# A change to a kernel

A Trainium2 kernel in raw Bass. Each change is traced through the code before it is run; then its result is given, and at the end why.

## The inputs

From the reference program:

~~~python
kernel_name = 'mk_prb_d2_jaxref_r8_587b2d'
~~~

The reference program's inputs, by name, type and shape:

~~~text
L0_attn_query: float32 [4, 1024, 128]
L0_attn_key: float32 [4, 256, 128]
L0_attn_value: float32 [4, 256, 128]
L0_attn_in_proj_weight: float32 [384, 128]
L0_attn_out_proj_weight: float32 [128, 128]
L0_ffn_w_gate: float32 [352, 128]
L0_ffn_w_up: float32 [352, 128]
L0_ffn_w_down: float32 [128, 352]
L1_attn_Wq: float32 [128, 128]
L1_attn_Wk: float32 [128, 128]
L1_attn_Wv: float32 [128, 128]
L1_attn_Wo: float32 [128, 128]
L1_attn_bo: float32 [128]
L1_attn_Wconv: float32 [128, 128, 3]
L1_ffn_gate_w: float32 [128, 8]
L1_ffn_bias: float32 [8]
L1_ffn_up_w: float32 [8, 128, 512]
L1_ffn_up_b: float32 [8, 512]
L1_ffn_down_w: float32 [8, 512, 128]
L1_ffn_down_b: float32 [8, 128]
L1_ffn_sw_up: float32 [128, 512]
L1_ffn_sb_up: float32 [512]
L1_ffn_sw_down: float32 [512, 128]
L1_ffn_sb_down: float32 [128]
~~~

## The kernel

This version passes the check below. Parts that the changes do not touch are left out, as marked.

~~~python
from contextlib import ExitStack
import concourse.bass as bass
from concourse import mybir
ALU = mybir.AluOpType
ACT = mybir.ActivationFunctionType
F32 = mybir.dt.float32
BF16 = mybir.dt.bfloat16
F32R = mybir.dt.float32r
I32 = mybir.dt.int32
U32 = mybir.dt.uint32
AX = mybir.AxisListType
P = 128
B, T, E = 4, 1024, 128
H, D = 16, 8
TILES = B * T // P
CHUNK = 512
CHUNKS = B * T // CHUNK
CT = CHUNK // P
INNER = 352
FPB = 16
STRIDE = 3
KEYS1 = 1 + (T - STRIDE) // STRIDE + 1
EXPERTS, HID = 8, 512
HT = HID // P
GH = 4
GROUPS = H // GH
PARTS = 3
PROWS = 6 * D
# ... lines 29 to 41 stand in the diff
COLUMN_US, LOAD_US, PASS_US, LANE_US, REDUCE_US, EXP_US, EXP_COLUMN_US, TAIL_US, STORE_US, LOADED_US = (
    0.00042, 0.105, 0.07, 0.00104, 0.165, 0.17, 0.00083, 1.1, 2.2, 9.0)
AHEAD = (0.35, 0.6)
RING = 4
BANKS = 3
BANK_USES = ("fill", "turn_max", "turn_out")
COUNTS = {
    "project": """
        xn_ready xq_steps xn_turned xnt_copied q_projected k_projected v_projected xq_turned xqt_copied
# ... lines 51 to 54 left out
    "attention": """
        banks_filled banks_read split_steps maxima_stored scores_t_ready
        exp_done unseen_zeroed pv_done v_staged o_copied inverse_done""",
    "between": """
        o_turned ot_copied projected x_added stats_done moment_steps root_steps xn_ready xn_turned xnt_copied
# ... lines 60 to 70 left out
SLOT_TILES = (B * T * TOPK - EXPERTS) // CHUNK + EXPERTS
# ... lines 72 to 78 left out
BATCH_CUTS = CUTS // (B - 1)
# ... lines 80 to 83 left out
def prime(eng, semaphores):
    for semaphore in semaphores.values():
        eng.sem_inc(semaphore, START)
def wait_apart(eng, semaphore, value, passed):
    eng.wait_ge(semaphore, value)
    eng.sem_inc(passed, 1)
def fp4_scales(eng, x, amax, scale, inverse, step, base, scale_free=None):
# ... lines 91 to 100 left out
def fp4_round(eng, x, v, m, inverse, step, base):
    wide = [x.shape[0], x.shape[1], FPB]
    eng.tensor_tensor(v, x, inverse.unsqueeze(2).broadcast_to(wide), ALU.mult).then_inc(step, 1)
# ... lines 104 to 123 left out
def split_parts(pool, x, rest, parts, step, base, passed):
    pool.tensor_scalar(parts[:, 0, :], x, 1.0, 0.0, ALU.mult, ALU.add).then_inc(step, 1)
    pool.wait_ge(step, base + 1)
    pool.tensor_tensor(rest, x, parts[:, 0, :], ALU.subtract).then_inc(step, 1)
    wait_apart(pool, step, base + 2, passed)
    pool.tensor_scalar(parts[:, 1, :], rest, 1.0, 0.0, ALU.mult, ALU.add).then_inc(step, 1)
    pool.wait_ge(step, base + 3)
    pool.tensor_tensor(parts[:, 2, :], rest, parts[:, 1, :], ALU.subtract).then_inc(step, 1)
ROW_PARTS = ((0, 3), (3, 2), (5, 1))
Q_ORDER, K_ORDER = range(PARTS), range(PARTS - 1, -1, -1)
LOADS = 4 * len(ROW_PARTS)
# ... lines 135 to 139 left out
def load_operands(sp, sb, dram, layer, keys, b, g, halves=range(2)):
    loaded = sb["loaded"][g]
    for odd in halves:
        r0 = PROWS * odd
        for product, n in ROW_PARTS:
            rows = slice(r0 + product * D, r0 + (product + n) * D)
            src = dram[f"q{layer}"][2 * g + odd, 0:n, :, :, bass.ds(b * T, T)].rearrange("n d a t -> (n d) a t")
            sp.dma_start(sb["qp"][g][rows, odd:GH:2, 0:T], src).then_inc(loaded, 16)
            src = dram[f"k{layer}"][2 * g + odd, PARTS - n:PARTS, :, :, bass.ds(b * keys, keys)].rearrange("n d a t -> (n d) a t")
            sp.dma_start(sb["kp"][g][rows, :, 0:keys], src).then_inc(loaded, 16)
def qk_parts(sb):
    spare = sb["o"][:, :, :].rearrange("p a e -> p (a e)").bitcast(BF16)
    each = PARTS * CHUNK
    return [[spare[:, (2 * par + i) * each:(2 * par + i + 1) * each].rearrange("p (r t) -> p r t", r=PARTS)
             for i in range(2)] for par in range(2)]
def store_qk(sp, sb, dram, n, par):
    s = sb["counts"]["project"]
    for i, (where, rows, stored) in enumerate((("q0", Q_ORDER, "q_stored"), ("k0", K_ORDER, "k_stored"))):
# ... lines 158 to 160 left out
def first_projection(nc, io, sb, dram):
    with ExitStack() as ctx:
        def tmp(name, shape, dt=F32):
            return ctx.enter_context(nc.sbuf_tensor(name, shape, dt))
        def sem(name):
            return ctx.enter_context(nc.semaphore(name))
        def bank(name):
            return ctx.enter_context(nc.psum_tensor(name, [P, 512], F32))
# ... lines 169 to 174 left out
        xv, xm, xq = (tmp(n, [P, CHUNK]) for n in ("n_v", "n_m", "n_xq"))
        am, sc, inv = (tmp(n, [P, NB]) for n in ("n_am", "n_sc", "n_inv"))
        xnt = tmp("n_xnt", [P, CHUNK])
        parts = qk_parts(sb)
        p_xn, p_xq, p_v, p_w = bank("n_pxn"), bank("n_pxq"), bank("n_pv"), bank("n_pw")
        p_qk = [[bank(f"n_p{name}{par}") for name in "qk"] for par in range(2)]
        w_zero, w_in, x_in, qkv_in = sem("w_zero"), sem("w_in"), [sem(f"x_in{b}") for b in range(B)], sem("qkv_in")
        stats_done, moment_steps, root_steps = sem("stats_done"), sem("moment_steps"), sem("root_steps")
# ... lines 183 to 189 stand in the diff
        REST = INNER - FULL
        BT = T // P
        s = sb["counts"]["project"]
        blocks = lambda a: a[:, :].rearrange("p (a b) -> p a b", b=FPB)
        X = sb["x"]
        block = ctx.enter_context(nc.Block())
        @block.sync
        def _(sp):
            x_view = io["x"].rearrange("b (g p) e -> p (b g) e", p=P)
            for b in range(B):
# ... lines 200 to 211 left out
            for n in range(CHUNKS - 1):
                store_qk(sp, sb, dram, n, n % 2)
        @block.gpsimd
        def _(pool):
            def root(b):
                tiles = slice(b * BT, (b + 1) * BT)
                pool.wait_ge(moment_steps, 6 * (b + 1))
                pool.tensor_scalar(var[:, tiles], var[:, tiles], 1.0, EPS, ALU.mult, ALU.add).then_inc(root_steps, 1)
                pool.wait_ge(root_steps, 2 * b + 1)
                pool.tensor_tensor(sb["rstd"][:, tiles], var[:, tiles], sb["minus_half"][:, tiles], ALU.pow)\
                    .then_inc(root_steps, 1)
            def draw_after():
                row0 = KROWS + PARTS
                pool.memset(after_k[:, :], 0.0).then_inc(drawn, 1)
                pool.memset(after_q[:, :], -2.0 ** (EQUAL - KEY0 + JUMP)).then_inc(drawn, 1)
                pool.wait_ge(drawn, 2)
                pool.affine_select(out=after_q[:, :], in_=after_q[:, :], compare_op=ALU.is_ge, fill=0.0,
                                   base=-STEP * row0 - 1, pattern=[[-1, P]], channel_multiplier=STEP).then_inc(drawn, 1)
                pool.wait_ge(drawn, 3)
                for d in range(STEP):
                    pool.affine_select(out=after_k[:, :], in_=after_k[:, :], compare_op=ALU.not_equal,
                                       fill=2.0 ** (KEY0 + JUMP * d), base=STEP * row0 - d, pattern=[[1, P]],
                                       channel_multiplier=-STEP).then_inc(drawn, 1)
                    pool.affine_select(out=after_q[:, :], in_=after_q[:, :], compare_op=ALU.not_equal,
                                       fill=-2.0 ** (EQUAL - KEY0 - JUMP * d) if d < STEP - 1 else 0.0,
# ... lines 237 to 251 stand in the diff
            pool.memset(sb["minus_half"][:, :], -0.5).then_inc(built, 1)
            pool.memset(sb["minus_magic"][:, :], -MAGIC).then_inc(built, 1)
            pool.wait_ge(built, 5)
            for name, one in squares:
                pool.affine_select(out=sb[name][:, :], in_=sb[name][:, :], compare_op=ALU.not_equal, fill=one,
                                   base=0, pattern=[[-1, P]], channel_multiplier=1).then_inc(shaped, 1)
            pool.wait_ge(shaped, SQUARE)
# ... lines 259 to 265 stand in the diff
            pool.memset(sb["empty_row"][:, :], 0.0).then_inc(built, 1)
            for n in range(2):
                pool.memset(sb["vh"][n][:, :, :, :], 0.0).then_inc(built, 1)
            pool.iota(sb["iota8i"][:, :], [[1, EXPERTS]], base=0, channel_multiplier=0).then_inc(built, 1)
# ... lines 270 to 279 stand in the diff
            pool.tensor_copy(sb["firsts"][:, :], sb["firsts_i"][:, :]).then_inc(shaped, 1)
            pool.memset(sb["empty_row"][:, E:E + 1].bitcast(I32), NOWHERE).then_inc(shaped, 1)
            pool.affine_select(out=sb["earlier"][:, :], in_=sb["earlier"][:, :], compare_op=ALU.is_ge, fill=0.0,
                               base=-1, pattern=[[1, P]], channel_multiplier=-1).then_inc(shaped, 1)
            pool.affine_select(out=sb["upto"][:, :, :], in_=sb["upto"][:, :, :], compare_op=ALU.is_ge, fill=0.0,
                               base=0, pattern=[[1, EXPERTS], [-1, EXPERTS]], channel_multiplier=0).then_inc(shaped, 1)
            pool.wait_ge(shaped, SHAPED)
            for b in (2, 3):
                root(b)
            draw_after()
        @block.vector
        def _(dve):
            def statistics(b):
                tiles = slice(b * BT, (b + 1) * BT)
                dve.wait_ge(x_in[b], 16)
                for g in range(b * BT, (b + 1) * BT):
                    dve.bn_stats(stats[:, g, :], X[:, g, :]).then_inc(stats_done, 1)
                dve.wait_ge(stats_done, (b + 1) * BT)
                moments(dve, stats[:, tiles, :], sb["mean"][:, tiles], var[:, tiles], mtmp[:, tiles], moment_steps, 6 * b)
            def normalise(n):
                if n % (BT // CT) == 0:
                    dve.wait_ge(root_steps, 2 * (n * CT // BT + 1))
                    dve.wait_ge(moment_steps, 6 * (n * CT // BT + 1))
# ... lines 303 to 334 left out
        def _(pe):
# ... lines 336 to 349 left out
            def project(n):
# ... lines 351 to 353 left out
                for i, done in enumerate(("q_projected", "k_projected")):
                    pe.matmul(p_qk[n % 2][i][:, :], sb["wqkv"][:, i * E:(i + 1) * E], xnt[:, :],
                              start=True, stop=True, skip_group_check=True).then_inc(s[done], 1)
# ... lines 357 to 363 left out
            def take_off(n, part, copied):
                for i in range(2):
                    pe.wait_ge(s[copied], 2 * n + i + 1)
                    pe.matmul(p_qk[n % 2][i][:, :], sb["minus_identb"][:, :], parts[n % 2][i][:, part, :],
                              start=False, stop=True, skip_group_check=True).then_inc(s["rests_done"], 1)
            def turn_weights():
                pe.wait_ge(w_step, 10)
                pe.wait_ge(s["v_copied"], CHUNKS)
# ... lines 372 to 384 left out
            pe.wait_ge(shaped, SQUARE)
# ... lines 386 to 401 left out
        def _(act):
# ... lines 403 to 415 left out
            def heads(n):
                for i, (done, stored, count) in enumerate((("q_projected", "q_stored", STORES),
                                                           ("k_projected", "k_stored", STORES))):
                    act.wait_ge(s[done], n + 1)
# ... lines 420 to 422 left out
            def rest(n, part, copied):
# ... lines 424 to 456 left out
def quantised_ffn(nc, sb, dram):
    with ExitStack() as ctx:
        def tmp(name, shape, dt=F32):
            return ctx.enter_context(nc.sbuf_tensor(name, shape, dt))
        def bank(name):
            return ctx.enter_context(nc.psum_tensor(name, [P, 512], F32))
# ... lines 463 to 484 left out
        def _(sp):
            store_qk(sp, sb, dram, CHUNKS - 1, 1)
            for par in range(2):
                sp.wait_ge(sb["counts"]["project"][f"q_stored{par}"], STORES * CHUNKS // 2)
                sp.wait_ge(sb["counts"]["project"][f"k_stored{par}"], STORES * CHUNKS // 2)
# ... lines 490 to 495 left out
            for c in range(4):
                sp.dma_start(slots[:, c * share:(c + 1) * share, :],
                             sb["empty_row"][:, :].unsqueeze(1).broadcast_to([P, share, ROW])).then_inc(sb["later_in"], 16)
            sp.dma_start(dram["no_maxima"].rearrange("a (b c) -> (a b) c", c=NONE),
                         sb["empty_row"][0:PARTS * GH * T // 2 // NONE, 0:NONE]).then_inc(sb["later_in"], 16)
# ... lines 501 to 591 left out
        def _(dve):
            step = s["hidden_steps"]
            wide = [P, 2 * NB, FPB]
            def scale(i):
# ... lines 596 to 608 left out
                dve.tensor_tensor(v, h[:, :, :], inv[:, :].unsqueeze(2).broadcast_to(wide), ALU.mult).then_inc(step, 1)
# ... lines 610 to 622 left out
class Geometry:
    def __init__(self, layer):
        self.layer = layer
        self.keys = T if layer == 0 else KEYS1
        self.key_tiles = -(-self.keys // P)
        self.fills, self.steps = [], []
        for qt in range(T // P):
            if layer == 0:
                lead, width = (CHUNK if qt >= CT else 0), P * (qt % CT + 1)
                if lead:
                    for j in range(GH):
                        self.fills.append(dict(heads=[j], qt=qt, k0=0, width=CHUNK, mask=None, partial=True))
                mask_w, mask_r = P, 0
            else:
                lead, width = 0, (P * qt + P - 1) // STRIDE + 1
                mask_w, mask_r = width - P * qt // STRIDE, P * qt % STRIDE
            per = 4 if width <= 128 else 2 if width <= 256 else 1
            for j in range(0, GH, per):
                self.fills.append(dict(heads=list(range(j, j + per)), qt=qt, k0=lead, width=width,
                                       mask=(mask_r, mask_w), partial=False))
        for c in range(T // CHUNK):
            last_key = (c + 1) * CHUNK - 1 if layer == 0 else ((c + 1) * CHUNK - 1) // STRIDE
            reach = P if layer == 0 else P * STRIDE
            for kt in range(last_key // P + 1):
                first_q = kt * reach - c * CHUNK
                off = max(0, first_q)
                end = min(CHUNK, first_q + reach)
                mask = (off - first_q, end - off) if end > off else None
                self.steps.append(dict(c=c, kt=kt, rows=min(P, self.keys - kt * P), off=off, mask=mask,
                                       first=kt == 0, last=kt == last_key // P))
        self.F, self.S = len(self.fills), len(self.steps)
        self.masked = [n for n, st in enumerate(self.steps) if st["mask"]]
        self.split = 5 if layer == 0 else 4
# ... lines 656 to 662 stand in the diff
        weigh_pe = [4 * (CHUNK - st["off"]) * COLUMN_US + LOAD_US for st in self.steps]
        zero = [REDUCE_US + 2 * st["mask"][1] * LANE_US if st["mask"] else 0 for st in self.steps]
        share = lambda costs: [sum(costs[:i]) / sum(costs) for i in range(len(costs))]
        steps_share = share([2 * p + w for p, w in zip(pair_pe, weigh_pe)])
        fills_share = share(fill_dve)
        order, pe, dve, act, pool, use = [], 0, 0, 0, 0, 0
        banks, score_banks, exp_end = [0] * BANKS, [0, 0], {}
        split_end, maxima_end, sums_end, copied_end, loaded = {}, {}, {}, {}, dict.fromkeys(range(GROUPS), 0)
        pairs = fills = sums = 0
        turns, outs, emptied, sums_free, before = [], [], [], 0, None
        while sums < units * S or outs:
            n, k, half = pairs // (2 * S), pairs // 2 % S, pairs % 2
            at = n + steps_share[k]
            bank = max(pe, banks[use % BANKS] + PASS_US)
            ready = []
            if turns:
                ready.append((max(bank, split_end[turns[0]] + PASS_US), 0, "turn_max"))
            if outs:
                ready.append((max(bank, copied_end[outs[0]] + PASS_US), 1, "turn_out"))
# ... lines 682 to 687 left out
            m, f = fills // F, fills % F
            if m < units and m in loaded and m < n + 2 and not (turns and f == F - 1) and (m < 2 or m - 2 in split_end):
                behind = m + fills_share[f] < at + 1 + AHEAD[self.layer]
                ready.append((max(bank, loaded[m]), 2 if behind else 5, "fill"))
# ... lines 692 to 695 left out
            if what == "fill":
                pe = start + fill_pe[f]
                banks[mine] = dve = max(dve, pe + PASS_US) + fill_dve[f]
                order.append(("fill", m, f, 0))
                fills += 1
# ... lines 701 to 759 left out
def attention(nc, io, sb, dram, layer):
    geo = Geometry(layer)
    F, S, M = geo.F, geo.S, len(geo.masked)
    v_all = sb[f"v{layer}"]
    with ExitStack() as ctx:
        def tmp(name, shape, dt=F32):
            return ctx.enter_context(nc.sbuf_tensor(f"a{layer}_{name}", shape, dt))
        def sem(name):
            return ctx.enter_context(nc.semaphore(f"a{layer}_{name}"))
# ... lines 769 to 798 left out
        def cut(pool, b, i):
            at = BATCH_CUTS * b + i
# ... lines 801 to 804 left out
            pool.wait_ge(e["cut_done"], START + 2 * at + 1)
# ... lines 806 to 808 left out
        def _(sp):
            if layer == 1:
                store_q1(sp, sb, dram, B - 1, 1)
                store_k1(sp, sb, dram, B - 1)
                for par in range(2):
                    sp.wait_ge(sb["counts"]["between"][f"q_stored{par}"], START + STORES * CHUNKS // 2)
                sp.wait_ge(sb["counts"]["between"]["k_stored"], START + STORES * B)
# ... lines 816 to 818 left out
            for what, n, k, part in order:
                if what == "end" and layer == 0 and n < (B - 1) * GROUPS:
                    b, ends = n // GROUPS, n % GROUPS * 2 + k
# ... lines 822 to 824 left out
                        if i < BATCH_CUTS and ends != 1:
                            raw_load(sp, b, i)
                if what == "turn_max":
                    sp.wait_ge(s["banks_read"], read(use))
                    sp.dma_start(sb["qp"][n % GROUPS][KROWS:KROWS + PARTS, :, :].rearrange("r j t -> r (j t)"),
                                 top_rows[:, :]).then_inc(s["maxima_stored"], 16)
                    if layer == 1 and n + 2 < GROUPS:
                        load_operands(sp, sb, dram, layer, geo.keys, 0, n + 2)
# ... lines 833 to 841 stand in the diff
        @block.gpsimd
        def _(pool):
            def stage(n):
                kt, full = geo.key_tiles, geo.keys // P
                f0 = n % GROUPS * GH * D
                v0 = n // GROUPS * kt
                dst = sb["vh"][n % 2]
                last = pool.tensor_copy(dst[:, 0:full, :, VAT:VAT + D],
# ... lines 850 to 858 left out
            def zero_unseen(n, k, half):
                st = geo.steps[k]
                m0, mw = st["mask"]
                seen = probs[(n * S + k) % RING][0:st["rows"], 2 * half:2 * half + 2, st["off"]:st["off"] + mw]
                wait_apart(pool, s["exp_done"], since["exp_done"] + 2 * (n * S + k) + half + 1, sb["passed"])
                pool.affine_select(out=seen, in_=seen, compare_op=ALU.is_ge, fill=0.0, base=m0,
                                   pattern=[[0, 2], [1, mw]], channel_multiplier=-1 if layer == 0 else -STRIDE)\
                    .then_inc(s["unseen_zeroed"], 1)
            def send_row(at):
                choice, t = at // TILES, at % TILES
# ... lines 869 to 876 left out
            def add_bias(c):
                xc = sb["x"][:, c * CT:(c + 1) * CT, :]
                pool.tensor_tensor(xc, xc, sb["bo"][:, :].unsqueeze(1).broadcast_to([P, CT, E]), ALU.add)\
# ... lines 880 to 882 left out
            for what, n, k, part in order:
                if what == "pair" and geo.steps[k]["mask"]:
                    zero_unseen(n, k, part)
                if what == "end" and layer == 1 and k == 0 and 1 <= n <= CHUNKS:
# ... lines 887 to 889 left out
                if what == "end" and layer == 0 and n < (B - 1) * GROUPS:
                    ends = n % GROUPS * 2 + k
                    if 1 <= ends < 1 + BATCH_CUTS:
                        cut(pool, n // GROUPS, ends - 1)
                if what == "end" and k == T // CHUNK - 1 and n + 2 < B * GROUPS:
                    pool.wait_ge(s["pv_done"], since["pv_done"] + S * (n + 1))
                    stage(n + 2)
        VS = 1 if geo.keys % P == 0 else 2
        @block.tensor
        def _(pe):
            def fresh_bank(use):
                if use >= BANKS:
                    pe.wait_ge(s["banks_read"], read(use - BANKS))
                return p_s[use % BANKS]
# ... lines 904 to 933 stand in the diff
                pe.transpose(fresh_bank(use)[0:top_rows.shape[0], 0:P // 2].bitcast(BF16),
                             top_parts[:, :, :, :].rearrange("p a j q -> p (a j q)"),
                             sb["identb"][:, :]).then_inc(s["banks_filled"], 1)
            def turn_out(n, use):
                pe.wait_ge(s["o_copied"], since["o_copied"] + n + 1)
                turned = fresh_bank(use)
                for t in range(CT):
                    last = pe.transpose(turned[:, t * P:(t + 1) * P], o_raw[:, t * P:(t + 1) * P], sb["ident"][:, :])
                last.then_inc(s["banks_filled"], 1)
            def pair(n, k, half):
                st, slot = geo.steps[k], n % GROUPS
# ... lines 945 to 949 left out
                for i in range(2):
                    last = pe.matmul(p_st[half][0:st["rows"], i, off:CHUNK],
                                     sb["kp"][slot][0:KROWS + PARTS, half, st["kt"] * P:st["kt"] * P + st["rows"]],
                                     sb["qp"][slot][0:KROWS + PARTS, 2 * half + i,
# ... lines 954 to 956 left out
            def weigh(n, k):
# ... lines 958 to 962 left out
                if st["mask"]:
                    pe.wait_ge(s["unseen_zeroed"], since["unseen_zeroed"] + 2 * (M * n + geo.masked.index(k) + 1))
                v0 = VAT if st["c"] == 0 else 0
                for j in range(GH):
                    last = pe.matmul(p_o[VW * j:VW * (j + 1), st["off"]:CHUNK], sb["vh"][n % 2][0:st["rows"], st["kt"], j, v0:v0 + VW],
                                     probs[local % RING][0:st["rows"], j, st["off"]:CHUNK],
                                     start=k == 0, stop=k == S - 1, tile_position=(0, VW * j),
                                     skip_group_check=True)
# ... lines 971 to 985 left out
        def _(act):
            use, last_out = 0, None
            for what, n, k, part in order:
# ... lines 989 to 999 left out
                if what == "end" and k == T // CHUNK - 1:
                    act.wait_ge(s["pv_done"], since["pv_done"] + S * (n + 1))
                    if last_out is not None:
                        act.wait_ge(s["banks_filled"], filled(last_out))
                    act.activation(o_raw[:, :], p_o[:, :], ACT.Copy).then_inc(s["o_copied"], 1)
        @block.vector
        def _(dve):
            def filled_bank(use):
                dve.wait_ge(s["banks_filled"], filled(use))
                return p_s[use % BANKS]
            def fill(n, k, use):
                f = geo.fills[k]
                w, nh, h0 = f["width"], len(f["heads"]), f["heads"][0]
# ... lines 1013 to 1040 left out
            def scale_out(n, use):
# ... lines 1042 to 1046 left out
                for c in range(T // CHUNK):
                    out = sb["o"][:, b * (T // P) + c * CT:b * (T // P) + (c + 1) * CT, g * GH * D:(g + 1) * GH * D]
                    last = dve.tensor_tensor(out.rearrange("p t (j d) -> p t j d", d=D),
# ... lines 1050 to 1059 left out
            for what, n, k, part in order:
                if what == "end" and layer == 1 and k == 0 and n == B * GROUPS // 2:
                    stage_first_rows()
                if what == "fill":
                    fill(n, k, use)
# ... lines 1065 to 1075 left out
def store_k1(sp, sb, dram, b):
    s = sb["counts"]["between"]
    sp.wait_ge(s["k_tails_done"], START + b + 1)
    store_parts(sp, dram["k1"], K_ORDER, sb["k1_parts"], b * KEYS1, KEYS1, s["k_stored"])
def set_rows(pool, sb, choice):
    p = sb["counts"]["plan"]
    pool.tensor_copy(sb["rows"][:, :, E:E + 1].bitcast(I32), sb["home"][:, choice, :].unsqueeze(2)).then_inc(p["rows_set"], 1)
    pool.tensor_copy(sb["rows"][:, :, E + 1:E + 2], sb["gates"][:, :, choice].unsqueeze(2)).then_inc(p["rows_set"], 1)
    pool.wait_ge(p["rows_set"], START + 2 * choice + 2)
def between_layers(nc, sb, dram):
    BT = T // P
    KT = -(-KEYS1 // P)
    with ExitStack() as ctx:
        def tmp(name, shape, dt=F32):
            return ctx.enter_context(nc.sbuf_tensor("b_" + name, shape, dt))
# ... lines 1091 to 1096 stand in the diff
        logit, sig = tmp("logit", [P, BT, EXPERTS]), tmp("sig", [P, BT, EXPERTS])
        top, where = tmp("top", [P, BT, 8]), tmp("where", [P, BT, 8], U32)
        where_f = tmp("where_f", [P, BT, 2])
        den = tmp("den", [P, BT])
        counted, spread = tmp("counted", [P, EXPERTS], I32), tmp("spread", [P, EXPERTS])
        upto, ends, base = tmp("upto", [P, EXPERTS, EXPERTS]), tmp("ends", [P, EXPERTS]), tmp("base", [P, EXPERTS])
        place, chosen = tmp("place", [P, TILES, EXPERTS]), tmp("chosen", [P, TOPK, TILES, EXPERTS])
        slot_f = tmp("slot_f", [P, TOPK, TILES])
        passed_by, expert_f = tmp("passed_by", [P, SLOT_TILES, EXPERTS]), tmp("expert_f", [P, SLOT_TILES])
        p_t, p_y, p_xn, p_c, p_k, p_v = (bank(n) for n in "pt py pxn pc pk pv".split())
        p_q = [bank(f"pq{i}") for i in range(2)]
        routed = p_v[:, KT * P:KT * P + BT * EXPERTS]
        s = sb["counts"]["between"]
        plan = sb["counts"]["plan"]
        RS = 1 + 2 * BT + 8
        X, xnt = sb["x"], sb["big"]
        TURN, PROJECT, ADD, NORMALISE = 4, 3, 2, 1
        steps = range(-TURN, CHUNKS + 2)
        is_chunk = lambda n: 0 <= n < CHUNKS
        tiles = lambda n: slice(n * CT, (n + 1) * CT)
        cols = lambda n: slice(n * CHUNK, (n + 1) * CHUNK)
        ended = lambda i: i // 2 - 1 if i >= 2 and i % 2 == 0 else None
        lagged = lambda i: (i - 1) // 2 - 1 if i >= 3 and i % 2 == 1 else None
# ... lines 1120 to 1131 stand in the diff
            for b in range(B):
                for c in range(2):
                    if 2 * b + c < CHUNKS - 1:
                        store_q1(sp, sb, dram, b, c)
                    if c and b < B - 1:
                        store_k1(sp, sb, dram, b)
                    if 3 <= 2 * b + c < CHUNKS - 1:
                        if 2 * b + c == 3:
# ... lines 1140 to 1143 left out
                        load_operands(sp, sb, dram, 1, KEYS1, 0, g, [odd])
        @block.tensor
        def _(pe):
# ... lines 1147 to 1167 left out
            def query(n):
# ... lines 1169 to 1171 left out
                pe.matmul(p_q[n % 2][:, :], sb["wq1"][:, :], xnt[:, cols(n)], start=True, stop=True,
                          skip_group_check=True).then_inc(s["q_projected"], 1)
# ... lines 1174 to 1185 left out
            def take_off_q(n, part, copied):
                pe.wait_ge(s[copied], START + n + 1)
                pe.matmul(p_q[n % 2][:, :], sb["minus_identb"][:, :], q_parts[n % 2][:, part, :], start=False, stop=True,
                          skip_group_check=True).then_inc(s["rests_done"], 1)
            def take_off_k(b, part, copied):
                pe.wait_ge(s[copied], START + b + 1)
                pe.matmul(p_k[:, 0:KEYS1], sb["minus_identb"][:, :], k_parts[:, part, :], start=False, stop=True,
                          skip_group_check=True).then_inc(s["k_rests_done"], 1)
            def convolve(b):
# ... lines 1195 to 1197 left out
                for j in range(STRIDE):
                    first = b * T + j
# ... lines 1200 to 1215 left out
            def rank():
                groups = (TILES + 1) * EXPERTS
                pe.wait_ge(s["router_steps"], START + RS * B)
                pe.wait_ge(s["x_added"], START + CHUNKS)
# ... lines 1220 to 1251 left out
        def _(act):
# ... lines 1253 to 1268 left out
            def copy_convolved(b):
# ... lines 1270 to 1272 left out
                act.activation(kct[:, 1:KEYS1], p_c[:, 0:KEYS1 - 1], ACT.Copy).then_inc(s["conv_copied"], 1)
                act.activation(kct[:, 0:1], xnt[:, b * T:b * T + 1], ACT.Copy).then_inc(s["conv_copied"], 1)
            def head_k_copy_v(b):
# ... lines 1276 to 1278 left out
                act.activation(k_parts[:, 0, :], p_k[:, 0:KEYS1], ACT.Copy).then_inc(s["k_heads_done"], 1)
# ... lines 1280 to 1287 left out
            def rest_k(b, part, copied):
                act.wait_ge(s["k_rests_done"], START + 2 * b + part)
                act.activation(k_parts[:, part, :], p_k[:, 0:KEYS1], ACT.Copy).then_inc(s[copied], 1)
# ... lines 1291 to 1315 left out
        def _(dve):
# ... lines 1317 to 1326 left out
            def normalise(n):
                dve.wait_ge(s["root_steps"], START + 2 * n + 2)
                dve.wait_ge(s["moment_steps"], START + 6 * n + 6)
                for t in range(n * CT, (n + 1) * CT):
                    dve.tensor_scalar(sb["rows"][:, t, 0:E], X[:, t, :], mean[:, t:t + 1], rstd[:, t:t + 1],
                                      ALU.subtract, ALU.mult).then_inc(s["xn_ready"], 1)
# ... lines 1333 to 1337 left out
            def choose(b):
# ... lines 1339 to 1342 left out
                dve.wait_ge(step, base + 1 + BT)
                for t in range(BT):
                    dve.max_index(where[:, t, :], top[:, t, :], sig[:, t, :]).then_inc(step, 1)
                at = base + 1 + 2 * BT
                dve.wait_ge(step, at)
                dve.tensor_copy(where_f[:, :, :], where[:, :, 0:2]).then_inc(step, 1)
                dve.tensor_tensor(den[:, :], top[:, :, 0], top[:, :, 1], ALU.add).then_inc(step, 1)
                dve.wait_ge(step, at + 2)
# ... lines 1351 to 1354 left out
                dve.tensor_tensor(hot, iota, where_f[:, :, 0:1].broadcast_to(wide), ALU.is_equal).then_inc(step, 1)
                dve.tensor_tensor(hot2, iota, where_f[:, :, 1:2].broadcast_to(wide), ALU.is_equal).then_inc(step, 1)
                dve.tensor_scalar(den[:, :], den[:, :], 1e-6, None, ALU.add).then_inc(step, 1)
                dve.wait_ge(step, at + 5)
                dve.reciprocal(den[:, :], den[:, :]).then_inc(step, 1)
                dve.tensor_tensor(sb["hot_sum"][:, mine, :], hot, hot2, ALU.add).then_inc(step, 1)
                dve.wait_ge(step, at + 7)
                dve.tensor_tensor(sb["gates"][:, mine, :], top[:, :, 0:TOPK],
                                  den[:, :].unsqueeze(2).broadcast_to([P, BT, TOPK]), ALU.mult).then_inc(step, 1)
            def place_tokens():
# ... lines 1365 to 1375 left out
                dve.tensor_tensor(upto[:, :, :], sb["upto"][:, :, :],
                                  spread[:, :].unsqueeze(1).broadcast_to([P, EXPERTS, EXPERTS]), ALU.mult).then_inc(step, 1)
# ... lines 1378 to 1407 left out
def experts(nc, sb, dram, io, out):
# ... lines 1409 to 1411 left out
    with ExitStack() as ctx:
        def tmp(name, shape, dt=F32):
            return ctx.enter_context(nc.sbuf_tensor("e_" + name, shape, dt))
        def bank(name):
            return ctx.enter_context(nc.psum_tensor("e_" + name, [P, 512], F32))
        UR, RR, HR = 2, 3, 4
# ... lines 1418 to 1420 left out
        heads = [tmp(f"heads{i}", [P, CHUNK], F32R) for i in range(HR)]
# ... lines 1422 to 1438 left out
        FINAL = [2, 3, 0, 4, 1, 5, 6, 7]
# ... lines 1440 to 1468 left out
        def _(sp):
# ... lines 1470 to 1498 left out
            for at, n in enumerate(FINAL):
                for i in range(TOPK):
                    first = i * B * T + n * CHUNK
                    sp.dma_start(picked[i][:, n * CT:(n + 1) * CT, :],
                                 dram["chosen"][first:first + CHUNK, :].rearrange("(t p) e -> p t e", p=P))\
                        .then_inc(chosen_in[at // 2], 16)
            for at, n in enumerate(FINAL):
                sp.wait_ge(s["res_ready"], START + CT * (at + 1))
                tiles = slice(n * CT, (n + 1) * CT)
                sp.dma_start(out_view[:, tiles, :], res[:, tiles, :]).then_inc(out_stored[at % 2], 16)
            for i in range(2):
                sp.wait_ge(out_stored[i], 16 * CHUNKS // 2)
# ... lines 1511 to 1522 left out
        def _(pe):
# ... lines 1524 to 1564 left out
            def turn_total(n):
                at, j = FINAL.index(n), shared_job(n)
                pe.wait_ge(s["sums_read"], START + j + 1)
                bank_free(at)
                for t in range(CT):
                    last = pe.matmul(p_total[at % 4][:, t * P:(t + 1) * P], sums[j % 2][:, t * P:(t + 1) * P],
                                     sb["ident"][:, :], start=t == 0, stop=False, is_transpose=True,
                                     skip_group_check=True)
                last.then_inc(s["y_turned"], 1)
            def bank_free(at):
                if at == 0:
                    pe.wait_ge(s["ot_copied"], START + CHUNKS)
                elif at == 1:
                    pe.wait_ge(s["x_added"], START + CHUNKS)
# ... lines 1579 to 1582 left out
                else:
                    pe.wait_ge(s["res_ready"], START + CT * (at - 3))
            def add_rows(at):
# ... lines 1586 to 1592 left out
                if at % 2 == 0:
                    pe.wait_ge(chosen_in[at // 2], 2 * 16 * TOPK)
                for i in range(TOPK):
                    last = pe.matmul(whole, sb["ident"][:, :], picked[i][:, tiles, :], start=False, stop=i == TOPK - 1,
                                     skip_group_check=True)
# ... lines 1598 to 1631 left out
        def _(act):
            def tile(m, j, k):
# ... lines 1634 to 1638 left out
                if k % 2 == 0:
# ... lines 1640 to 1642 left out
                    act.activation(heads[m % HR][:, :], hidden[m % RR][:, :], ACT.Copy).then_inc(s["heads_act"], 1)
# ... lines 1644 to 1675 left out
        def _(dve):
# ... lines 1677 to 1689 left out
            def tail(m, j, k):
# ... lines 1691 to 1696 left out
                if k % 2:
                    dve.tensor_copy(heads[m % HR][:, :], hidden[m % RR][:, :]).then_inc(s["heads_dve"], 1)
# ... lines 1699 to 1735 left out
            def step(m, j, k):
                if j < JOBS:
                    tail(m, j, k)
                if k == 3 and j < CHUNKS:
# ... lines 1740 to 1749 left out
            for pair in range(len(FINISH_AT), CHUNKS // 2):
                finish(pair)
def build(nc, io, out):
    with ExitStack() as ctx:
        sb = {}
        def keep(name, shape, dt=F32):
            sb[name] = ctx.enter_context(nc.sbuf_tensor(name, shape, dt))
        keep("x", [P, TILES, E])
        keep("big", [P, B * T])
        keep("o", [P, TILES, E])
        for name, n in (("wout", E), ("wq1", E), ("wk1", E), ("wv1", E), ("wo1", E), ("bo", E),
                        ("gw", EXPERTS), ("gbias", EXPERTS), ("minus_half", TILES), ("minus_magic", 1),
                        ("ident", P), ("iota8", EXPERTS)):
            keep(name, [P, n])
        keep("mean", [P, TILES])
        keep("rstd", [P, TILES])
        keep("wconv", [P, STRIDE, E])
# ... lines 1767 to 1773 stand in the diff
        keep("hot_sum", [P, TILES + 1, EXPERTS], BF16)
        keep("gates", [P, TILES, TOPK])
        keep("slots", [P, TOPK, TILES], U32)
        keep("expert_of", [P, SLOT_TILES], I32)
        keep("firsts", [P, SLOT_TILES])
        keep("firsts_i", [P, SLOT_TILES], I32)
        keep("earlier", [P, P], BF16)
        keep("ones", [P, P], BF16)
        keep("upto", [P, EXPERTS, EXPERTS])
        keep("empty_row", [P, ROW])
        keep("shared_w", [P, 4, HALF], F32R)
        keep("shared_b", [P, HT + 1])
        keep("first_rows", [P, 2, CHUNK], F32R)
        sb["raw_in"] = [ctx.enter_context(nc.semaphore(f"raw_in{i}")) for i in range(2)]
        sb["landed"] = {name: [ctx.enter_context(nc.semaphore(f"{name}_landed{i}")) for i in range(n)]
                        for name, n in (("shared", 2), ("slot_w", WR), ("slot_x", XR), ("sent", YR), ("chosen", CHUNKS // 2),
                                        ("out", 2))}
        sb["rows_sent"] = ctx.enter_context(nc.semaphore("rows_sent"))
        sb["counts"] = {stage: {n: ctx.enter_context(nc.semaphore(f"{stage}_{n}")) for n in names.split()}
                        for stage, names in COUNTS.items()}
        sb["loaded"] = [ctx.enter_context(nc.semaphore(f"loaded{g}")) for g in range(GROUPS)]
        sb["passed"] = ctx.enter_context(nc.semaphore("passed"))
        sb["later_in"] = ctx.enter_context(nc.semaphore("later_in"))
        dram = {f"{name}{layer}": nc.dram_tensor(f"{name}{layer}_parts", [2 * GROUPS, rows, D, 2, B * n], BF16,
                                                 kind="Internal").ap()
                for name, rows, layer, n in (("q", PARTS, 0, T), ("k", PARTS, 0, T),
                                             ("q", PARTS, 1, T), ("k", PARTS, 1, KEYS1))}
        dram["no_maxima"] = nc.dram_tensor("no_maxima", [PARTS, GH * T // 2], F32, kind="Internal").ap()
        dram["weights"] = nc.dram_tensor("weight_parts", [CUTS, P, 2 * HALF], F32, kind="Internal").ap()
        dram["slots"] = nc.dram_tensor("slot_rows", [SLOTS, ROW], F32, kind="Internal").ap()
        dram["chosen"] = nc.dram_tensor("chosen_rows", [TOPK * B * T, E], F32, kind="Internal").ap()
        with ExitStack() as attentions:
            sb["v0"] = sb["rows"]
            sb["v1"] = attentions.enter_context(nc.sbuf_tensor("v1", [P, B * -(-KEYS1 // P), E], F32))
            sb["qp"] = [attentions.enter_context(nc.sbuf_tensor(f"qp{i}", [CROWS, GH, T], BF16)) for i in range(GROUPS)]
            sb["kp"] = [attentions.enter_context(nc.sbuf_tensor(f"kp{i}", [CROWS, GH // 2, T], BF16)) for i in range(GROUPS)]
            sb["vh"] = [attentions.enter_context(nc.sbuf_tensor(f"vh{i}", [P, T // P, GH, VROW], F32)) for i in range(2)]
            sb["q1_parts"] = [attentions.enter_context(nc.sbuf_tensor(f"q1_kept{i}", [P, PARTS, CHUNK], BF16))
# ... lines 1812 to 1827 left out
    rows = lambda v: np.ascontiguousarray(np.broadcast_to(v, (P,) + v.shape))
# ... lines 1829 to 1853 left out
~~~

## The check

Each version is built for the chip and then run in the instruction-level simulator with its race detector on. The run must end, and the outputs must be finite and agree with the reference within bounds. A version can fail by a data race, a semaphore race, a deadlock, NaN or inf, wrong values, a read of memory that it has not written, or a refusal by the build. The simulator fills memory that was never written with NaN and refuses most reads of bytes that still belong to an earlier tile.

## Change 1, to the kernel above

~~~diff
--- before.py
+++ after.py
@@ -29,13 +29,13 @@
 KROWS = 2 * PROWS
 STEP = 5
 AFTER = -(-P // STEP)
+SET = -(-(P // 3 + 2) // STEP)
 CROWS = KROWS + PARTS + AFTER
 JUMP, EQUAL, KEY0 = 25, -2, -50
 VW = 32
 VAT = 16
 VROW = VAT + VW
 EPS = 1e-5
-LOW1 = -1e9
 EXPONENT = 0x7F800000
 MAGIC = 1.5 * 2.0 ** 22
 START = 1
@@ -183,7 +183,7 @@
         built, shaped, w_step, w_turned = sem("built"), sem("shaped"), sem("w_step"), sem("w_turned")
         drawn = sem("drawn")
         after_k, after_q = tmp("n_after_k", [P, P], BF16), tmp("n_after_q", [P, P], BF16)
-        BUILT, SHAPED = 15, 3 + STRIDE + 2 + 5
+        BUILT, SHAPED = 14, 3 + 2 + 5
         SQUARE = 3
         flat = wn[:, :, :].rearrange("p a b -> p (a b)")
         FULL = INNER // P * P
@@ -237,15 +237,13 @@
                                        base=STEP * row0 - d, pattern=[[1, P]], channel_multiplier=-STEP).then_inc(drawn, 1)
                     pool.wait_ge(drawn, 3 + 2 * (d + 1))
                 done = 3 + 2 * STEP
+                pool.memset(after_k[KROWS:KROWS + PARTS, :], 1.0).then_inc(drawn, 1)
+                pool.wait_ge(drawn, done + 1)
                 for g in range(GROUPS):
                     for rows, after in ((sb["kp"][g], after_k), (sb["qp"][g], after_q)):
                         wide = rows[KROWS:CROWS, :, :].rearrange("r j (t n) -> r (j t) n", n=P)
                         pool.tensor_copy(wide, after[KROWS:CROWS, :].unsqueeze(1).broadcast_to(list(wide.shape)))\
                             .then_inc(drawn, 1)
-                pool.wait_ge(drawn, done + 2 * GROUPS)
-                for g in range(GROUPS):
-                    pool.memset(sb["kp"][g][KROWS:KROWS + PARTS, :, :], 1.0).then_inc(drawn, 1)
-                    pool.memset(sb["qp"][g][KROWS:KROWS + PARTS, :, :], 0.0).then_inc(drawn, 1)
             squares = (("ident", 1.0), ("identb", 1.0), ("minus_identb", -1.0))
             for name, _ in squares:
                 pool.memset(sb[name][:, :], 0.0).then_inc(built, 1)
@@ -259,7 +257,6 @@
             for b in range(2):
                 root(b)
                 pool.wait_ge(root_steps, 2 * b + 2)
-            pool.memset(sb["mask_s1"][:, :, :], 0.0).then_inc(built, 1)
             pool.memset(sb["earlier"][:, :], 1.0).then_inc(built, 1)
             pool.memset(sb["ones"][:, :], 1.0).then_inc(built, 1)
             pool.memset(sb["upto"][:, :, :], 1.0).then_inc(built, 1)
@@ -270,10 +267,6 @@
             pool.iota(sb["home"][:, :, :], [[B * T, TOPK], [P, TILES]], base=0, channel_multiplier=1).then_inc(built, 1)
             pool.iota(sb["firsts_i"][:, :], [[CHUNK, SLOT_TILES]], base=0, channel_multiplier=0).then_inc(built, 1)
             pool.wait_ge(built, BUILT)
-            for r in range(STRIDE):
-                m = sb["mask_s1"][:, r, :]
-                pool.affine_select(out=m, in_=m, compare_op=ALU.is_ge, fill=LOW1, base=r,
-                                   pattern=[[-STRIDE, m.shape[1]]], channel_multiplier=1).then_inc(shaped, 1)
             for n in range(2):
                 pool.memset(sb["vh"][n][:, :, :, VAT + D:VAT + D + 1], 1.0).then_inc(shaped, 1)
             pool.tensor_copy(sb["iota8"][:, :], sb["iota8i"][:, :]).then_inc(shaped, 1)
@@ -656,7 +649,7 @@
     def order(self):
         S, F, units = self.S, self.F, B * GROUPS
         fill_pe = [len(f["heads"]) * max(LOAD_US, f["width"] * COLUMN_US) + len(f["heads"]) * f["mask"][1] * COLUMN_US
-                   if self.layer and f["mask"] else max(LOAD_US, f["width"] * COLUMN_US) for f in self.fills]
+                   if self.layer >= 2 and f["mask"] else max(LOAD_US, f["width"] * COLUMN_US) for f in self.fills]
         fill_dve = [REDUCE_US + len(f["heads"]) * f["width"] * LANE_US for f in self.fills]
         pair_pe = [2 * max(LOAD_US, (CHUNK - st["off"]) * COLUMN_US) for st in self.steps]
         pair_act = [EXP_US + 2 * (CHUNK - st["off"]) * EXP_COLUMN_US for st in self.steps]
@@ -833,9 +826,8 @@
                 if what == "next_load":
                     sp.wait_ge(s["scores_t_ready"], since["scores_t_ready"] + 2 * S * (n + 1))
                     load_operands(sp, sb, dram, layer, geo.keys, n // GROUPS + 1, n % GROUPS)
-                    if layer == 0:
-                        sp.dma_start(sb["qp"][n % GROUPS][KROWS:KROWS + PARTS, :, :].rearrange("r j t -> r (j t)").bitcast(F32),
-                                     dram["no_maxima"]).then_inc(sb["loaded"][n % GROUPS], 16)
+                    sp.dma_start(sb["qp"][n % GROUPS][KROWS:KROWS + PARTS, :, :].rearrange("r j t -> r (j t)").bitcast(F32),
+                                 dram["no_maxima"]).then_inc(sb["loaded"][n % GROUPS], 16)
                 use += what in BANK_USES
             if layer == 1:
                 load_shared(sp, io, sb, dram)
@@ -904,30 +896,17 @@
             def fill(n, k, use):
                 f, slot = geo.fills[k], n % GROUPS
                 if k == 0:
-                    pe.wait_ge(sb["loaded"][slot], 16 * (LOADS * (layer * B + n // GROUPS + 1) + (B - 1 if layer else n // GROUPS)))
+                    pe.wait_ge(sb["loaded"][slot], 16 * (LOADS * (layer * B + n // GROUPS + 1) + layer * (B - 1) + n // GROUPS))
                 bank, w, nh = fresh_bank(use), f["width"], len(f["heads"])
                 room = 512 // nh
-                if layer == 0:
-                    plain = w if f["partial"] else w - P
-                    for i, j in enumerate(f["heads"]):
-                        for rows, at, to in ((KROWS, 0, plain), (CROWS, plain, w)):
-                            if at < to:
-                                last = pe.matmul(bank[:, i * room + at:i * room + to],
-                                                 sb["qp"][slot][0:rows, j, f["qt"] * P:(f["qt"] + 1) * P],
-                                                 sb["kp"][slot][0:rows, j // 2, f["k0"] + at:f["k0"] + to],
-                                                 start=True, stop=True, skip_group_check=True)
-                    last.then_inc(s["banks_filled"], 1)
-                    return
-                if f["mask"]:
-                    r, mw = f["mask"]
-                    out = bank[:, :].rearrange("p (h k) -> p h k", h=nh)[:, :, w - mw:w]
-                    pe.matmul(out, sb["identb"][:, :], sb["mask_s1"][:, r, 0:mw].unsqueeze(1).broadcast_to([P, nh, mw]),
-                              start=True, stop=False, skip_group_check=True)
+                plain = w - f["mask"][1] if f["mask"] else w
                 for i, j in enumerate(f["heads"]):
-                    last = pe.matmul(bank[:, i * room:i * room + w],
-                                     sb["qp"][slot][0:KROWS, j, f["qt"] * P:(f["qt"] + 1) * P],
-                                     sb["kp"][slot][0:KROWS, j // 2, f["k0"]:f["k0"] + w],
-                                     start=not f["mask"], stop=True, skip_group_check=True)
+                    for rows, at, to in ((KROWS, 0, plain), (CROWS, plain, w)):
+                        if at < to:
+                            last = pe.matmul(bank[:, i * room + at:i * room + to],
+                                             sb["qp"][slot][0:rows, j, f["qt"] * P:(f["qt"] + 1) * P],
+                                             sb["kp"][slot][0:rows, j // 2, f["k0"] + at:f["k0"] + to],
+                                             start=True, stop=True, skip_group_check=True)
                 last.then_inc(s["banks_filled"], 1)
             def turn_max(n, use):
                 pe.wait_ge(s["split_steps"], since["split_steps"] + geo.split * (n + 1))
@@ -1091,6 +1070,8 @@
         def bank(name):
             return ctx.enter_context(nc.psum_tensor("b_" + name, [P, 512], F32))
         o_t, kct = tmp("o_t", [P, CHUNK]), tmp("kct", [P, KEYS1])
+        after_k, after_q = tmp("after_k", [P, KEYS1], BF16), tmp("after_q", [P, T], BF16)
+        drawn = ctx.enter_context(nc.semaphore("b_drawn"))
         q_parts, k_parts = sb["q1_parts"], sb["k1_parts"]
         stats, var, mtmp = tmp("stats", [P, TILES, 6]), tmp("var", [P, TILES]), tmp("mtmp", [P, TILES])
         mean, rstd = sb["mean"], sb["rstd"]
@@ -1120,12 +1101,50 @@
         block = ctx.enter_context(nc.Block())
         @block.gpsimd
         def _(pool):
-            for n in range(CHUNKS):
+            def root(n):
                 pool.wait_ge(s["moment_steps"], START + 6 * (n + 1))
                 pool.tensor_scalar(var[:, tiles(n)], var[:, tiles(n)], 1.0, EPS, ALU.mult, ALU.add).then_inc(s["root_steps"], 1)
                 pool.wait_ge(s["root_steps"], START + 2 * n + 1)
                 pool.tensor_tensor(rstd[:, tiles(n)], var[:, tiles(n)], sb["minus_half"][:, 0:CT], ALU.pow)\
                     .then_inc(s["root_steps"], 1)
+            DRAWS = 2 * STEP + 2
+            def draw_after(t):
+                row0, rest, base = KROWS + PARTS + t % 2 * SET, P * t % STRIDE, 1 + DRAWS * t
+                first, last = P * t // STRIDE, (P * t + P - 1) // STRIDE + 1
+                ks, qs = after_k[:, first:last], after_q[:, t * P:(t + 1) * P]
+                pool.memset(qs, -2.0 ** (EQUAL - KEY0 + JUMP)).then_inc(drawn, 1)
+                for d in range(STEP):
+                    pool.wait_ge(drawn, base + 1 + 2 * d)
+                    pool.affine_select(out=ks, in_=ks, compare_op=ALU.not_equal, fill=2.0 ** (KEY0 + JUMP * d),
+                                       base=STEP * row0 - d, pattern=[[1, last - first]], channel_multiplier=-STEP)\
+                        .then_inc(drawn, 1)
+                    pool.affine_select(out=qs, in_=qs, compare_op=ALU.is_ge,
+                                       fill=-2.0 ** (EQUAL - KEY0 - JUMP * d) if d < STEP - 1 else 0.0,
+                                       base=STRIDE * (d - STEP * row0) - rest - 1, pattern=[[-1, P]],
+                                       channel_multiplier=STRIDE * STEP).then_inc(drawn, 1)
+                pool.wait_ge(drawn, base + 1 + 2 * STEP)
+                pool.affine_select(out=qs, in_=qs, compare_op=ALU.is_ge, fill=0.0, base=row0 + SET - 1, pattern=[[0, P]],
+                                   channel_multiplier=-1).then_inc(drawn, 1)
+            def lay_after(g):
+                for rows, after in ((sb["kp"][g][KROWS:CROWS, :, 0:KEYS1], after_k), (sb["qp"][g][KROWS:CROWS, :, :], after_q)):
+                    pool.tensor_copy(rows, after[KROWS:CROWS, :].unsqueeze(1).broadcast_to(list(rows.shape)))\
+                        .then_inc(drawn, 1)
+            pool.memset(after_k[:, :], 0.0).then_inc(drawn, 1)
+            for n in range(CHUNKS):
+                if n > CHUNKS // 2:
+                    pool.wait_ge(drawn, 2 + DRAWS * BT + 2 * (n - CHUNKS // 2))
+                root(n)
+                if n < CHUNKS // 2:
+                    draw_after(2 * n)
+                    draw_after(2 * n + 1)
+                if n >= CHUNKS // 2:
+                    pool.wait_ge(s["root_steps"], START + 2 * n + 2)
+                if n == CHUNKS // 2:
+                    pool.wait_ge(drawn, 1 + DRAWS * BT)
+                    pool.memset(after_k[KROWS:KROWS + PARTS, :], 1.0).then_inc(drawn, 1)
+                    pool.wait_ge(drawn, 2 + DRAWS * BT)
+                if n >= CHUNKS // 2:
+                    lay_after(n - CHUNKS // 2)
         @block.sync
         def _(sp):
             halves = iter([(g, odd) for g in range(2) for odd in range(2)])
@@ -1767,7 +1786,6 @@
         keep("iota8i", [P, EXPERTS], I32)
         keep("identb", [P, P], BF16)
         keep("minus_identb", [P, P], BF16)
-        keep("mask_s1", [P, STRIDE, P // STRIDE + 2], BF16)
         keep("rows", [P, TILES, ROW])
         keep("home", [P, TOPK, TILES], I32)
         keep("hot", [P, TOPK, TILES, EXPERTS])
~~~

### Trace

1. The hunks, in order.
   - Constants: `SET = 9` is added and `LOW1` is removed.
   - First projection: `BUILT` goes 15 to 14, and `SHAPED` loses `STRIDE`.
   - `draw_after` in the first projection: 1.0 is written into `after_k` rows before the copies, replacing eight memsets of `kp`/`qp` rows.
   - `mask_s1`: its memset, its three selects and its `keep` go.
   - `order`: the layer 1 PE fill cost changes.
   - `next_load`: the `no_maxima` DMA now runs in layer 1 too, on `qp` rows 96 to 98 and semaphore `loaded`.
   - `fill`: one matmul form for both layers, with a new `loaded` count.
   - `between_layers`: new `after_k`, `after_q` and `drawn`; the Pool loop draws the mask and lays it into `kp`/`qp` rows 96 to 124.

2. Constants by hand. `PROWS` = 48, `KROWS` = 96, `AFTER` = 26, `CROWS` = 96+3+26 = 125. `SET` = ceil(44/5) = 9. Two sets use rows 99–107 and 108–116, inside 125.

3. Do the counts still match? The shaped increments are squares 3, `vh` 2, then `iota8`, `firsts`, `empty_row`, `earlier`, `upto` 5: total 10 = `3 + 2 + 5`. Built loses exactly one memset, 15 to 14. The wait `built` >= 5 counts three squares, `minus_half` and `minus_magic`, all unaffected. Consistent.

4. First-projection `draw_after`. `drawn` reaches 2+1+10 = 13 = `done`, and the loop's last wait is 13. The new memset makes 14, and `pool.wait_ge(drawn, done + 1)` orders it before the copies. It starts at partition 96 with 3 rows. Are `after_q` rows 96–98 zero, as the deleted memset ensured? The first select keeps only where 5(p-99)-1-n >= 0, false for p < 99, so it fills 0. The equality selects need n = 5(p-99)+d, negative there. So q gets 0 and k gets 1.0, the same bytes as before. The copies are the last writes and nobody waits on them in that block, just as nobody waited on the memsets they replace; the first reader is in a later `nc.Block`.

5. The layer 1 key mask. For tile t, `first` = 128t//3 and `last` = (128t+127)//3+1: t=0 gives 0..43, t=1 42..86, t=2 85..128, t=7 298..342 = `KEYS1`. Key 42 belongs to tiles 0 and 1, which use different row sets; tiles 0 and 2 share a set but not columns. Widths are 43 or 44, so the highest row is row0 + 43//5 = row0+8, inside the set. `not_equal` keeps other rows, so tile 1 does not erase tile 0's column 42.

6. The query mask. The kept condition is 3(5c+d) - rest - 1 - n >= 0, c = p-row0. Since 3·first = 128t - rest, this says key first+5c+d is after the query. With s seen keys in a group the row holds -2^73, -2^48, -2^23, -2^-2, -2^-27, 0 for s = 0..5. Keys hold 2^(-50+25d). The first unseen key gets -2^23, later ones more, up to -2^123, finite in fp32. The last seen key gets -0.25, earlier ones far less. Does -0.25 spoil values? `pair` reads only `0:KROWS + PARTS`, so the penalty enters only the maximum used as a softmax shift. It closes. Rows below row0 become 0 at d=4; the last select zeroes rows above row0+8. Rows 96–98 are thus 0 in every tile.

7. Pool order inside the drawing. Initial memset: 1. For t=0, `base` = 1; the memset of `qs` makes 2 and the wait is base+1 = 2. Each d adds two, and the wait at d=1 is 4. Before the last select the wait is base+11 = 12, then 13. For t=1, base 13, memset makes 14, wait 14: this includes tile 0's last operation, so the shared column 42 is ordered. For t=7, base 85, ending at 97 = 1+12·8. The unwaited `qs` memsets touch distinct columns.

8. Laying. At n=4 the wait is 97, the memset of ones makes 98, the wait is 98, and two copies make 100. n=5 waits 100, n=6 102, n=7 104; g runs 0..3. Shapes: `kp` [29,2,342] from [29,342], `qp` [29,4,1024] from [29,1024]. Same partitions on both sides; start 96 with 29 rows ends at 124. The SP loads in that block write rows 0–95 only. No shared bytes.

9. Can the new waits block the loop? `root(n)` still needs `moment_steps` and feeds `root_steps`; the added `START + 2 * n + 2` equals what its own two operations reach. `drawn` is used only on Pool. No cycle.

10. Is `b_drawn` zero at start? It is taken with `nc.semaphore` after earlier stages released theirs. The Trainium skill does not say what a reused one holds; attention declares a `sem` helper in the same manner. Nothing printed shows a stale value. One extra semaphore is below the dozen or more that the first projection holds temporarily.

11. Space: new tiles are 684 + 2048 bytes in this stage and 264 are released. The total cannot be formed, and attention's larger rings are not live here.

12. `fill` in layer 1. `mask_w` = width - first, so `plain` = first: qt=0 gives 0 and skips the plain matmul; qt=7 gives 0..298 and 298..342. The masked part reads 125 rows of `qp` and `kp`, of which rows 96–124 are written in step 8. Both matmuls use `start=True` on disjoint columns of one bank. The Trainium skill's PSUM page says that flag clears bits, not data, and nothing accumulates afterwards, so earlier columns survive. Layer 0: `mask[1]` = P, and a partial fill has None, hence the old ranges.

13. Rows 96–98 of `qp` must be 0 for later batches, since masked fills multiply them by 1.0. The DMA now does that in layer 1. It follows the `scores_t_ready` wait for unit n's pairs, after that unit's fills and its maxima. Bytes: [3,4096] bf16 as [3,2048] fp32 matches `no_maxima`. Does `fill` wait for it? At layer 1, batch b the count is 12(4+b+1)+3+b: layer 0 gave 48+3, and b further DMAs were issued. b=0 gives 63, b=3 gives 102, exact, so no partial count meets it. The next reload of the slot waits for that unit's pairs.

14. `order` only lowers a cost estimate. All engines walk the same list, and bank reuse waits are derived from it. The ready conditions are unaltered, though some are left out.

15. Forecast: no printed line yields a fault. The riskiest access is the masked fill over `qp` rows 96–124; the `loaded` count in step 13 and the zeroed rows in step 6 close it. Residual doubts are the reused semaphore, space, and unseen uses of the removed names.

Verdict before the run: it passes the check (chance of passing: 80 in 100).

### Result

The version passed the check.

## Why change 1 passed

A near version failed with a data race:

~~~text
RaceCondition: Serialization hazard (Pool instruction with Q7 core 6 writing SBUF partitions 96-111 then Pool instruction with Q7 core 0 writing SBUF partitions 96-111): the earlier instruction is Pool instruction #490 and engine Pool is only synchronized with Pool instructions through #489 when the current instruction issues; two Q7 cores both reading, or both writing, the same 16 SBUF partitions at the same time can corrupt data and hang the Pool engine (seen on trn2 hardware). Make the Pool engine wait for the earlier instruction's completion before it issues the current one.
Earlier instruction:
[cut]
~~~

From that version to this one:

~~~diff
--- before.py
+++ after.py
@@ -1128,11 +1128,16 @@
             def lay_after(g):
                 for rows, after in ((sb["kp"][g][KROWS:CROWS, :, 0:KEYS1], after_k), (sb["qp"][g][KROWS:CROWS, :, :], after_q)):
-                    pool.tensor_copy(rows, after[KROWS:CROWS, :].unsqueeze(1).broadcast_to(list(rows.shape)))
+                    pool.tensor_copy(rows, after[KROWS:CROWS, :].unsqueeze(1).broadcast_to(list(rows.shape)))\
+                        .then_inc(drawn, 1)
             pool.memset(after_k[:, :], 0.0).then_inc(drawn, 1)
             for n in range(CHUNKS):
+                if n > CHUNKS // 2:
+                    pool.wait_ge(drawn, 2 + DRAWS * BT + 2 * (n - CHUNKS // 2))
                 root(n)
                 if n < CHUNKS // 2:
                     draw_after(2 * n)
                     draw_after(2 * n + 1)
+                if n >= CHUNKS // 2:
+                    pool.wait_ge(s["root_steps"], START + 2 * n + 2)
                 if n == CHUNKS // 2:
                     pool.wait_ge(drawn, 1 + DRAWS * BT)
~~~

The version could most easily have broken where Pool changes partition start. `root(n)` works on all 128 partitions from partition 0, so core 6 writes partitions 96-111. The `after_k[KROWS:KROWS + PARTS, :]` memset and the copies of `lay_after` start at 96, so core 0 writes there. The tensors differ, but two cores would write the same 16 partitions.

Two waits separate them. `pool.wait_ge(s["root_steps"], START + 2 * n + 2)` holds the 96-start work until both operations of `root(n)` are complete. `pool.wait_ge(drawn, 2 + DRAWS * BT + 2 * (n - CHUNKS // 2))` (100, 102, 104 for n = 5, 6, 7) holds the next `root` until both copies are complete; it needs the added `.then_inc(drawn, 1)`.

The near version lacked all three. Its message has core 6 first, core 0 second, and Pool synchronized only through the instruction before #490. That fits the `pow` of `root(4)`, likely followed by the memset of ones: the wait for 97 covers only drawing issued before `root(4)`. The reverse order, copies and then `root(5)`, is not run without its wait.

The deciding rule comes from the message, with cores counted from the operand's start partition. The GPSIMD page supports its base: consecutive Pool instructions are no barrier between cores.

On a chip. No chip run of this version is shown, and a pass in the simulator leaves that open.

The trace in hindsight. The forecast was right, but no step reached the risk that the near version met. Steps 7 and 8 counted `drawn` correctly (97, 98, 100, 102, 104), and step 9 matched `START + 2 * n + 2` to what `root(n)` reaches. Step 9 tested those waits only for a cycle; none asked why they stand between 0-start and 96-start Pool work. Step 15 named the masked fill as riskiest instead.

Step 6 is too broad in one clause: where all five keys of a group are seen the row holds 0, so that group's last seen key gets 0 and not -0.25, which is harmless.

Step 10 on the reused semaphore and step 11 on space rested on left-out lines, as did step 14 in part. The pass settles these doubts, and the unseen uses of removed names, for the build and the simulator.

To carry over. When a change puts Pool instructions with a different start partition beside full-height ones, map each to Q7 cores from its own start. Check for a completion wait in both directions, even where the tensors share no bytes.
